# A change to a kernel

A Trainium2 kernel in Tile for eight cores. Each change is traced through the code before it is run; then its result is given, and at the end why.

## The inputs

From the reference program:

~~~python
kernel_name = 'mk_decoder_postln_d1_seqx_r4_12008f'
~~~

The reference program's inputs, by name, type and shape, before any split over the cores:

~~~text
x: bfloat16 [16, 256, 256]
ctx_1024: bfloat16 [16, 256, 256]
L0_attn_W_in: bfloat16 [1024, 256]
L0_attn_b_in: bfloat16 [1024]
L0_attn_conv_w: bfloat16 [512, 1, 4]
L0_attn_conv_b: bfloat16 [512]
L0_attn_W_ssm: bfloat16 [32, 512]
L0_attn_b_ssm: bfloat16 [32]
L0_attn_A: bfloat16 [32, 32]
L0_attn_Bv: bfloat16 [32]
L0_attn_Cv: bfloat16 [32]
L0_attn_Dv: bfloat16 [512]
L0_attn_W_out: bfloat16 [256, 512]
L0_attn_b_out: bfloat16 [256]
L0_xattn_Wq: bfloat16 [256, 256]
L0_xattn_bq: bfloat16 [256]
L0_xattn_Wk: bfloat16 [256, 256]
L0_xattn_bk: bfloat16 [256]
L0_xattn_Wv: bfloat16 [256, 256]
L0_xattn_bv: bfloat16 [256]
L0_xattn_Wo: bfloat16 [256, 256]
L0_xattn_bo: bfloat16 [256]
L0_ffn_Wr: bfloat16 [256, 8]
L0_ffn_W1: bfloat16 [8, 256, 1024]
L0_ffn_W2: bfloat16 [8, 1024, 256]
~~~

## The kernel

This version passes the check below.

~~~python
from concourse import mybir
import concourse.bass as bass
from concourse.replica_groups import get_cc_xor_peer_info
F32 = mybir.dt.float32
BF = mybir.dt.bfloat16
I32 = mybir.dt.int32
I16 = mybir.dt.int16
AF = mybir.ActivationFunctionType
OP = mybir.AluOpType
ET = mybir.EngineType
AX = mybir.AxisListType
EPS = 1e-5
CAP = 640.0
TINY = 2.0 ** -40
RZ_HI, RZ_LO = 1e20, 1e-30
def input_shard_spec():
    rows = (("core_a", "core_b", "hbm"), None, None)
    return {"x": rows, "ctx_1024": rows}
def kernel(tc, ins, outs):
    with tc.sbuf_pool(name="sb", bufs=1) as pool:
        with tc.manual_schedule(engines={ET.PE, ET.Activation, ET.DVE, ET.Pool}):
            _body(tc, ins, outs[0], pool)
def _body(tc, ins, out, pool):
    nc = tc.nc
    V, S, T, G, SY = nc.vector, nc.scalar, nc.tensor, nc.gpsimd, nc.sync
    m = "L0_attn_"
    a = "L0_xattn_"
    f = "L0_ffn_"
    def sb(shape, dt, name, **k):
        return pool.tile(shape, dt, name=name, **k)
    xf = ins["x"][:, :, :].flatten_outer_dims()
    cf = ins["ctx_1024"][:, :, :].flatten_outer_dims()
    ones = sb([128, 128], BF, "ones")
    V.memset(ones[:], 1.0)
    rows = sb([128, 2, 256], BF, "rows")
    V.memset(rows[:], 0.0)
    xT = sb([128, 2, 512], BF, "xT")
    SY.dma_start_transpose(out=xT[:], in_=xf)
    winT = sb([128, 2, 1024], BF, "winT")
    SY.dma_start_transpose(out=winT[:, :, 0:512], in_=ins[m + "W_in"][0:512, :])
    SY.dma_start_transpose(out=winT[:, :, 512:1024], in_=ins[m + "W_in"][512:1024, :])
    wssmT = sb([128, 4, 32], BF, "wssmT")
    SY.dma_start_transpose(out=wssmT[:], in_=ins[m + "W_ssm"][:, :])
    woutT = sb([128, 4, 512], BF, "woutT")
    SY.dma_start_transpose(out=woutT[:, :, 0:256], in_=ins[m + "W_out"][:, :])
    cwb = sb([128, 16], BF, "cwb")
    pra = sb([12, 128], BF, "pra")
    prb = sb([10, 128], BF, "prb")
    Aw = sb([32, 32], BF, "Aw")
    BC = sb([32, 3], BF, "BC")
    ident = sb([128, 128], BF, "ident")
    G.affine_select(out=ident[:], in_=ones[:], pattern=[[1, 128]], compare_op=OP.is_equal, fill=0.0,
                    base=0, channel_multiplier=-1)
    with nc.allow_non_contiguous_dma(reason="small parameters"):
        S.dma_start(out=Aw[:], in_=ins[m + "A"][:, :])
        G.dma_start(out=BC[:, 0:1], in_=ins[m + "Cv"][:].unsqueeze(1))
        S.dma_start(out=cwb[:].rearrange("p (c k) -> p c k", k=4),
                    in_=ins[m + "conv_w"][:, 0, :].rearrange("(c p) k -> p c k", p=128))
        S.dma_start(out=pra[0:8, :], in_=ins[m + "b_in"][:].rearrange("(c p) -> c p", p=128))
        S.dma_start(out=pra[8:12, :], in_=ins[m + "conv_b"][:].rearrange("(c p) -> c p", p=128))
        S.dma_start(out=rows[0:1, 0, :], in_=ins[m + "b_out"][:].unsqueeze(0))
        S.dma_start(out=rows[0:1, 1, :], in_=ins[a + "bo"][:].unsqueeze(0))
        G.dma_start(out=BC[:, 1:2], in_=ins[m + "Bv"][:].unsqueeze(1))
        G.dma_start(out=BC[:, 2:3], in_=ins[m + "b_ssm"][:].unsqueeze(1))
        G.dma_start(out=prb[0:4, :], in_=ins[m + "Dv"][:].rearrange("(c p) -> c p", p=128))
        G.dma_start(out=prb[4:6, :], in_=ins[a + "bq"][:].rearrange("(c p) -> c p", p=128))
        G.dma_start(out=prb[6:8, :], in_=ins[a + "bk"][:].rearrange("(c p) -> c p", p=128))
        G.dma_start(out=prb[8:10, :], in_=ins[a + "bv"][:].rearrange("(c p) -> c p", p=128))
    ctxT = sb([128, 2, 512], BF, "ctxT")
    SY.dma_start_transpose(out=ctxT[:], in_=cf)
    wT = {}
    for n in ("Wk", "Wv", "Wq", "Wo"):
        wT[n] = sb([128, 2, 256], BF, n + "T")
    SY.dma_start_transpose(out=wT["Wk"][:], in_=ins[a + "Wk"][:, :])
    xn = sb([128, 4, 256], BF, "xn")
    SY.dma_start(out=xn[:], in_=xf.rearrange("(j p) d -> p j d", p=128))
    for n in ("Wv", "Wq", "Wo"):
        SY.dma_start_transpose(out=wT[n][:], in_=ins[a + n][:, :])
    wr = sb([128, 2, 8], BF, "wr")
    SY.dma_start(out=wr[:], in_=ins[f + "Wr"][:, :].rearrange("(k p) e -> p k e", p=128))
    w1 = sb([128, 8, 2, 1024], BF, "w1")
    w2 = sb([128, 8, 8, 256], BF, "w2")
    for e in range(8):
        SY.dma_start(out=w1[:, e, :, :], in_=ins[f + "W1"][e, :, :].rearrange("(k p) f -> p k f", p=128))
        SY.dma_start(out=w2[:, e, :, :], in_=ins[f + "W2"][e, :, :].rearrange("(k p) d -> p k d", p=128))
    rank_a = nc.partition_id(engines=(ET.Activation, ET.SP))
    S.preload_act_table(AF.Silu)
    xhp = sb([128, 4, 2, 260], BF, "xhp")
    V.memset(xhp[:, :, :, 0:3], 0.0)
    vpad = sb([32, 388], BF, "vpad")
    V.memset(vpad[:, 0:131], 0.0)
    emask = sb([128, 2], F32, "emask")
    par = sb([128, 1], I32, "par")
    nhalf = sb([128, 2], F32, "nhalf")
    vaug = sb([128, 4, 16, 17], BF, "vaug")
    cwf = sb([128, 16], F32, "cwf")
    pr = sb([128, 22], F32, "pr")
    dg = sb([128, 16, 128], BF, "dg", tag="dg")
    xs = sb([128, 4, 512], BF, "xs")
    sg = sb([128, 4, 512], BF, "sg", tag="sg")
    g = sb([128, 4, 512], BF, "g", tag="g")
    ident2 = sb([128, 128], BF, "ident2")
    kT = sb([128, 2, 2, 512], BF, "kT")
    bob = sb([128, 256], BF, "bob")
    s = sb([128, 4], F32, "s")
    u = sb([128, 4, 32], BF, "u")
    kp = sb([128, 384], BF, "kp")
    bqk = sb([128, 6], F32, "bqk")
    bvb = sb([128, 2], BF, "bvb")
    bcf = sb([32, 3], F32, "bcf")
    vv = sb([32, 256], F32, "vv")
    pq = [sb([32, 2, 32], F32, f"pq{i}") for i in range(2)]
    x1 = sb([128, 4, 256], BF, "x1")
    x1T = sb([128, 2, 512], BF, "x1T")
    qT = sb([128, 2, 512], BF, "qT")
    pre1 = sb([128, 4, 256], F32, "pre1", tag="pre1")
    def ln_stats(src, mv, i):
        st = sb([128, 6], F32, "lnst", bufs=3)
        V.bn_stats(out=st[:], in_=src)
        V.bn_aggr(out=mv[i][:], in_=st[:])
        V.tensor_scalar(mv[i][:, 1:2], mv[i][:, 1:2], EPS, None, op0=OP.add)
        G.tensor_tensor(mv[i][:, 1:2], mv[i][:, 1:2], nhalf[:, 0:1], op=OP.pow)
    def ln_apply(dst, src, mv, i):
        V.tensor_scalar(dst, src, mv[i][:, 0:1], mv[i][:, 1:2], op0=OP.subtract, op1=OP.mult)
    def mv_tile(nm):
        return [sb([128, 2], F32, nm, bufs=4) for _ in range(2)]
    def ln1_stt(j, z):
        p = pre1[:, j, :]
        V.scalar_tensor_tensor(p, z[:, 0:256], s[:, j:j + 1], p, op0=OP.mult, op1=OP.add)
    def ln1_pre(j, z, mv):
        ln1_stt(j, z)
        ln_stats(pre1[:, j, :], mv, j % 2)
    def z_mm(j, ps):
        for c in range(4):
            T.matmul(ps[:], g[:, c, j * 128:j * 128 + 128], woutT[:, c, :], start=(c == 0), stop=(c == 3))
            if c == 2:
                T.matmul(ps[:, 256:512], ident2[:], xn[:, j, :], start=False, stop=False)
                T.matmul(ps[:, 256:512], ones[:], rows[:, 0, :], start=False, stop=False)
        S.activation(pre1[:, j, :], ps[:, 256:512], AF.Copy)
    def x1_tr(b, ps):
        for i in range(2):
            for k in range(2):
                T.transpose(ps[:, k * 256 + i * 128:k * 256 + i * 128 + 128], x1[:, 2 * b + i, k * 128:k * 128 + 128], ident[:])
    def q_mm(b, gi, ps):
        for k in range(2):
            T.matmul(ps, wT["Wq"][:, k, gi * 128:gi * 128 + 128], x1T[:, k, b * 256:b * 256 + 256], start=(k == 0), stop=(k == 1))
    def v_mm(j, ps):
        for k in range(2):
            T.matmul(ps, ctxT[:, k, j * 128:j * 128 + 128], wT["Wv"][:, k, :], start=(k == 0), stop=(k == 1))
    with tc.psum_pool(name="psf", bufs=1) as pf:
        def bank(name, dt=F32):
            return pf.tile([128, 512 if dt == F32 else 1024], dt, name=name, tag="p", bufs=8)
        def chain(i):
            n = 1 << i
            ps = bank("pw_ps")
            cur, nxt = pq[i % 2], pq[(i + 1) % 2]
            if n < 128:
                T.matmul(ps[0:32, 0:32], cur[:, 1, :], cur[:, 0, :], start=True, stop=True)
                T.matmul(ps[0:32, 32:64], cur[:, 0, :], cur[:, 1, :], start=True, stop=True)
            T.matmul(ps[0:32, 64:64 + n], cur[:, 1, :], vv[:, 0:n], start=True, stop=True)
            if n < 128:
                V.tensor_copy(nxt[:].rearrange("p a b -> p (a b)"), ps[0:32, 0:64])
            V.tensor_copy(vv[:, n:2 * n], ps[0:32, 64:64 + n])
        def diag(eng, c):
            for i in range(4 * c, 4 * c + 4):
                eng.tensor_scalar(dg[:, i, :], ident[:], cwf[:, i:i + 1], None, op0=OP.mult)
        def xh_mm(c):
            ps = bank("xh_ps")
            for k in range(2):
                T.matmul(ps[:], winT[:, k, c * 128:c * 128 + 128], xT[:, k, :], start=(k == 0), stop=(k == 1))
            dst = xhp[:, c, :, 3:259]
            if c % 2:
                S.activation(dst, ps[:].rearrange("p (b t) -> p b t", b=2), AF.Identity, bias=pr[:, c:c + 1])
            else:
                V.tensor_scalar(dst, ps[:].rearrange("p (b t) -> p b t", b=2), pr[:, c:c + 1], None, op0=OP.add)
        def gate(c):
            ps = bank("gt_ps")
            for k in range(2):
                T.matmul(ps[:], winT[:, k, 512 + c * 128:640 + c * 128], xT[:, k, :], start=(k == 0), stop=(k == 1))
            S.activation(sg[:, c, :], ps[:], AF.Silu, bias=pr[:, 4 + c:5 + c])
        def conv(c):
            ps = bank("cv_ps")
            for k in range(4):
                T.matmul(ps[:], dg[:, c * 4 + k, :], xhp[:, c, :, k:k + 256], start=(k == 0), stop=(k == 3))
            S.activation(xs[:, c, :], ps[:], AF.Silu, bias=pr[:, 8 + c:9 + c])
        cacc = sb([128, 2, 256], F32, "cacc")
        def convd(k):
            src, w = xhp[:, 3, :, k:k + 256], cwf[:, 12 + k:13 + k]
            if k == 0:
                V.tensor_scalar(cacc[:], src, w, None, op0=OP.mult)
            else:
                V.scalar_tensor_tensor(cacc[:], src, w, cacc[:], op0=OP.mult, op1=OP.add)
            if k == 3:
                S.activation(xs[:, 3, :], cacc[:].rearrange("p b t -> p (b t)"), AF.Silu, bias=pr[:, 11:12])
        def gmul(c):
            V.tensor_tensor(g[:, c, :], xs[:, c, :], sg[:, c, :], op=OP.mult)
        V.tensor_copy(pq[0][:, 1, :], Aw[:])
        V.transpose(pq[0][:, 0, :], pq[0][:, 1, :])
        V.tensor_copy(vv[:, 0:1], BC[:, 0:1])
        V.tensor_copy(cwf[:], cwb[:])
        wrm = bank("wrm")
        for i in range(28):
            T.matmul(wrm[:, 0:128], ones[:], ones[:], start=True, stop=True)
        chain(0)
        for i in range(5):
            T.matmul(wrm[:, 0:128], ones[:], ones[:], start=True, stop=True)
        ps = bank("pr_ps", BF)
        T.transpose(ps[:, 0:12], pra[:], ident[0:12, 0:12])
        V.tensor_copy(pr[:, 0:12], ps[:, 0:12])
        diag(G, 2)
        xh_mm(0)
        chain(1)
        xh_mm(1)
        diag(V, 0)
        xh_mm(2)
        xh_mm(3)
        chain(2)
        gate(0)
        diag(V, 1)
        chain(3)
        convd(0)
        convd(1)
        gate(1)
        conv(0)
        chain(4)
        gmul(0)
        convd(2)
        conv(1)
        chain(5)
        gmul(1)
        ps = bank("prb_ps", BF)
        T.transpose(ps[:, 0:10], prb[:], ident[0:10, 0:10])
        V.tensor_copy(pr[:, 12:22], ps[:, 0:10])
        G.tensor_scalar(ident2[:], ident[:], 2.0, None, op0=OP.mult)
        for c in range(4):
            G.tensor_scalar(woutT[:, c, 256:512], woutT[:, c, 0:256], pr[:, 12 + c:13 + c], None, op0=OP.mult)
        gate(2)
        chain(6)
        gate(3)
        convd(3)
        G.iota(par[:], [[0, 1]], base=0, channel_multiplier=1)
        G.memset(nhalf[:], -0.5)
        G.memset(bob[:], 0.0)
        G.memset(vaug[:, :, :, 16:17], 1.0)
        conv(2)
        chain(7)
        V.tensor_copy(bcf[:], BC[:])
        V.tensor_copy(bvb[:], pr[:, 20:22])
        V.tensor_scalar(vpad[:, 131:387], vv[:], bcf[:, 1:2], None, op0=OP.mult)
        gmul(3)
        gmul(2)
        S.preload_act_table(AF.Exp)
        V.tensor_scalar(par[:], par[:], 16, None, op0=OP.bitwise_and)
        V.tensor_scalar(emask[:, 1:2], par[:], 1.0 / 16, None, op0=OP.mult)
        V.tensor_scalar(emask[:, 0:1], emask[:, 1:2], -1.0, 1.0, op0=OP.mult, op1=OP.add)
        V.tensor_scalar(bqk[:, 0:2], pr[:, 16:18], 0.25, None, op0=OP.mult)
        for gi in range(2):
            V.tensor_scalar(bqk[:, 2 + 2 * gi:4 + 2 * gi], emask[:], pr[:, 18 + gi:19 + gi], None, op0=OP.mult)
        kps, kr, ups = [None, None], bank("kr_ps"), bank("u_ps")
        def k_mm(gi):
            kps[gi] = bank("k_ps")
            for k in range(2):
                T.matmul(kps[gi][:], wT["Wk"][:, k, gi * 128:gi * 128 + 128], ctxT[:, k, :], start=(k == 0), stop=(k == 1))
        def k_ev(gi, eo, eng):
            if eng is S:
                S.activation(kT[:, gi, eo, :], kps[gi][:], AF.Identity, scale=emask[:, eo:eo + 1],
                             bias=bqk[:, 2 + 2 * gi + eo:3 + 2 * gi + eo])
            else:
                V.tensor_scalar(kT[:, gi, eo, :], kps[gi][:], pr[:, 18 + gi:19 + gi], emask[:, eo:eo + 1], op0=OP.add, op1=OP.mult)
        def s_mm():
            for k1 in range(32):
                T.matmul(sps[:, 0:4], kp[:, 128 - 4 * k1:256 - 4 * k1], u[:, :, k1], start=(k1 == 0), stop=False)
            for k1 in range(32):
                T.matmul(sps[:, 1:4:2], kp[:, 256 - 4 * k1:384 - 4 * k1], u[:, 0::2, k1], start=False, stop=(k1 == 31))
            V.tensor_copy(s[:], sps[:, 0:4])
        def v_first():
            ps = bank("v_ps")
            for i in range(2):
                v_mm(i, ps[:, i * 256:i * 256 + 256])
            S.activation(vaug[:, 0:2, :, 0:16], ps[:].rearrange("p (j h d) -> p j h d", j=2, d=16), AF.Copy)
        def u_mm(cs):
            for c in cs:
                T.matmul(ups[0:32, :], wssmT[:, c, :], xs[:, c, :], start=(c == 0), stop=(c == 2))
        k_mm(0)
        u_mm((0, 1, 3))
        for k0 in range(4):
            T.matmul(kr[32 * k0:32 * k0 + 32, 0:384], ident[0:32, 0:32], vpad[:, 3 - k0:387 - k0], start=True, stop=True)
        S.activation(kp[:], kr[:, 0:384], AF.Copy)
        u_mm((2,))
        for k0 in range(4):
            dst = u[32 * k0:32 * k0 + 32, :, :].rearrange("p a b -> p (a b)")
            V.tensor_scalar(dst, ups[0:32, k0::4], bcf[:, 2:3], None, op0=OP.add)
        sps = bank("s_ps")
        zp = [bank("z_ps") for _ in range(4)]
        mva, mvb = mv_tile("mv1"), mv_tile("mv1")
        k_ev(0, 0, S)
        k_ev(0, 1, S)
        z_mm(0, zp[0])
        s_mm()
        z_mm(1, zp[1])
        k_mm(1)
        ln1_pre(0, zp[0], mva)
        ln1_pre(1, zp[1], mva)
        z_mm(2, zp[2])
        k_ev(1, 0, S)
        k_ev(1, 1, S)
        z_mm(3, zp[3])
        for j in (0, 1):
            ln_apply(x1[:, j, :], pre1[:, j, :], mva, j % 2)
        ln1_stt(2, zp[2])
        ps = bank("x1t_ps", BF)
        x1_tr(0, ps)
        V.tensor_copy(x1T[:, :, 0:256], ps[:, 0:512].rearrange("p (k t) -> p k t", k=2))
        ln1_stt(3, zp[3])
        v_first()
        qps = [bank("q_ps") for _ in range(2)]
        for gi in range(2):
            q_mm(0, gi, qps[gi][:, 0:256])
        S.activation(qT[:, 0, 0:256], qps[0][:, 0:256], AF.Identity, scale=0.25, bias=bqk[:, 0:1])
        V.tensor_scalar(qT[:, 1, 0:256], qps[1][:, 0:256], pr[:, 16 + 1:16 + 2], 0.25, op0=OP.add, op1=OP.mult)
        ln_stats(pre1[:, 2, :], mvb, 0)
        ln_stats(pre1[:, 3, :], mvb, 1)
    x2 = sb([128, 4, 256], BF, "x2")
    x2T = sb([128, 2, 512], BF, "x2T")
    osb = sb([128, 4, 256], BF, "osb")
    oT = sb([128, 4, 2, 128], BF, "oT")
    units = [(b, gi, eo, ra) for b in range(2) for gi in range(2) for eo in range(2) for ra in range(2)]
    tri = sb([128, 128], BF, "tri")
    G.affine_select(out=tri[:], in_=ones[:], pattern=[[1, 128]], compare_op=OP.is_gt, fill=0.0,
                    base=0, channel_multiplier=-1)
    epst = sb([128, 1], F32, "epst")
    G.memset(epst[:], EPS)
    iot = sb([128, 512], I16, "iot")
    G.iota(iot[:], [[1, 512]], base=0, channel_multiplier=0, allow_small_or_imprecise_dtypes=True)
    w8 = sb([128, 8], F32, "w8")
    G.iota(w8[:], [[-1, 8]], base=8, channel_multiplier=0, allow_small_or_imprecise_dtypes=True)
    xsT = sb([128, 2, 1024], BF, "xsT")
    G.memset(xsT[:, :, 512:1024], 0.0)
    ye7 = [sb([128, 512], BF, f"ye7{i}") for i in range(4)]
    ye = [sb([128, 2, 512], BF, f"ye{i}") for i in range(2)]
    for t in ye + ye7:
        G.memset(t[:], 0.0)
    msk = sb([128, 8, 8], F32, "msk")
    G.iota(msk[:], [[1, 8], [-1, 8]], base=0, channel_multiplier=0, allow_small_or_imprecise_dtypes=True)
    G.tensor_scalar(msk[:], msk[:], 0.0, None, op0=OP.is_gt)
    every = [[sb([128, n, 256], BF, f"every{j}{n}") for n in (3, 4)] for j in range(4)]
    every_t = [t[:] for ts in every for t in ts]
    for t in every_t:
        G.memset(t, 0.0)
    mk = sb([128, 8], F32, "mk")
    pid = G.partition_id()
    G.tensor_copy(mk[:].unsqueeze(1), msk[:, bass.ds(pid, 1), :])
    with tc.psum_pool(name="psa", bufs=1) as pa:
        def mm_ps(name, w, dt=F32):
            return pa.tile([128, 512 if dt == F32 else 1024], dt, name=name, tag=f"mm{w}", bufs=1)
        rza = sb([128, 4, 2, 8], F32, "rza")
        clp = sb([128, 4, 2, 8], F32, "clp")
        bad = sb([128, 4, 2, 8], F32, "bad")
        badc = sb([128, 1], BF, "badc")
        badi = sb([1, 1], I32, "badi")
        sct, pet, avt, mvs, wop, lgp = {}, {}, {}, {}, {}, {}
        def scores(i):
            b, gi, eo, ra = units[i]
            sct[i] = sc = pa.tile([128, 2, 512], F32, name="sc", tag="sc", bufs=2)
            for kt in range(2):
                for r2 in range(2):
                    q = slice(32 * (2 * ra + r2), 32 * (2 * ra + r2) + 32)
                    ks = slice(b * 256 + kt * 128, b * 256 + kt * 128 + 128)
                    T.matmul(sc[:, r2, kt * 256:kt * 256 + 256], kT[q, gi, eo, ks], qT[q, gi, b * 256:b * 256 + 256], start=True, stop=True)
        def expo(i):
            pet[i] = sb([128, 2, 512], BF, "pexp", bufs=3)
            S.activation(pet[i][:], sct[i][:], AF.Exp)
        def avmm(i):
            b, gi, eo, ra = units[i]
            if i % 4 == 0:
                avt[b, gi] = pa.tile([128, 512], F32, name="av", tag="av", bufs=2)
            for r2 in range(2):
                hh = 2 * (2 * ra + r2) + eo
                for qt in range(2):
                    for kt in range(2):
                        o = qt * 136 + hh * 17
                        T.matmul(avt[b, gi][:, o:o + 17], pet[i][:, r2, kt * 256 + qt * 128:kt * 256 + qt * 128 + 128],
                                 vaug[:, b * 2 + kt, gi * 8 + hh, :], start=(kt == 0), stop=(kt == 1))
        def warm(i, n):
            t = avt[i // 8, (i // 4) % 2]
            for _ in range(n):
                T.matmul(t[:, 272:480], ones[:], dg[:, 0:2, 0:104], start=True, stop=True)
        def post_norm(b, k, parts=1):
            avv = avt[b, k][:, 0:272].rearrange("p (q h d) -> p q h d", q=2, d=17)
            rz = rza[:, 2 * b + k, :, :]
            V.reciprocal(rz, avv[:, :, :, 16])
            n = 2 // parts
            for q in range(0, 2, n):
                V.tensor_tensor(osb[:, 2 * b + q:2 * b + q + n, k * 128:k * 128 + 128].rearrange("p q (h d) -> p q h d", d=16),
                                avv[:, q:q + n, :, 0:16], rz[:, q:q + n, :].unsqueeze(3).broadcast_to([128, n, 8, 16]), op=OP.mult)
        def post_ot(b, k, eng):
            ps = mm_ps("ot_ps", 1, BF)
            for i in range(2):
                T.transpose(ps[:, i * 128:i * 128 + 128], osb[:, 2 * b + i, k * 128:k * 128 + 128], ident[:])
            dst = oT[:, 2 * b:2 * b + 2, k, :]
            src = ps[:, 0:256].rearrange("p (j t) -> p j t", j=2)
            if eng is V:
                V.tensor_copy(dst, src)
            else:
                S.activation(dst, src, AF.Copy)
        def wo_part(b, i, ps, part, last):
            if part == 0:
                T.matmul(ps, ident[:], x1[:, 2 * b + i, :], start=True, stop=False)
            elif part == 1:
                T.matmul(ps, ones[:], bob[:], start=False, stop=False)
            else:
                T.matmul(ps, oT[:, 2 * b + i, part - 2, :], wT["Wo"][:, part - 2, :], start=False, stop=(part == 3 and last))
        def post_wo(b, parts):
            for part in parts:
                if part == 0:
                    mvs[b] = mv_tile("mv2")
                    wop[b] = ps = mm_ps("wo_ps", 0)
                    T.matmul(ps[:], ident[:], x1[:, 2 * b:2 * b + 2, :], start=True, stop=False)
                elif part == 1:
                    T.matmul(wop[b][:], ones[:], bob[:].unsqueeze(1).broadcast_to([128, 2, 256]), start=False, stop=False)
                else:
                    for i in range(2):
                        wo_part(b, i, wop[b][:, i * 256:i * 256 + 256], part, i == 1)
                    if part == 3:
                        for i in range(2):
                            ln_stats(wop[b][:, i * 256:i * 256 + 256], mvs[b], i)
        def post_x2(b):
            for i in range(2):
                ln_apply(x2[:, 2 * b + i, :], wop[b][:, i * 256:i * 256 + 256], mvs[b], i)
        def post_x2t(b, eng):
            ps = pa.tile([128, 1024], BF, name="x2t_ps", tag="av", bufs=2)
            for i in range(2):
                for k in range(2):
                    T.transpose(ps[:, k * 256 + i * 128:k * 256 + i * 128 + 128], x2[:, 2 * b + i, k * 128:k * 128 + 128], ident[:])
            dst, src = x2T[:, :, b * 256:b * 256 + 256], ps[:, 0:512].rearrange("p (k t) -> p k t", k=2)
            if eng is V:
                V.tensor_copy(dst, src)
            else:
                S.activation(dst, src, AF.Copy)
        def f_v(j):
            ps = mm_ps("vb_ps", 0)
            v_mm(j, ps[:, 0:256])
            V.tensor_copy(vaug[:, j, :, 0:16], ps[:, 0:256].rearrange("p (h d) -> p h d", d=16))
        def f_ln1():
            for j in (2, 3):
                ln_apply(x1[:, j, :], pre1[:, j, :], mvb, j % 2)
        def f_bo():
            ps = mm_ps("bo_ps", 0)
            for k in range(2):
                T.matmul(ps[0:1, 0:256], bvb[:, k:k + 1], wT["Wo"][:, k, :], start=(k == 0), stop=(k == 1))
            V.tensor_tensor(bob[0:1, :], ps[0:1, 0:256], rows[0:1, 1, :], op=OP.add)
        def f_x1t():
            ps = mm_ps("x1tb_ps", 1, BF)
            x1_tr(1, ps)
            V.tensor_copy(x1T[:, :, 256:512], ps[:, 0:512].rearrange("p (k t) -> p k t", k=2))
        def f_q(gi):
            ps = mm_ps("qb_ps", 1)
            q_mm(1, gi, ps[:, 0:256])
            V.tensor_scalar(qT[:, gi, 256:512], ps[:, 0:256], pr[:, 16 + gi:17 + gi], 0.25, op0=OP.add, op1=OP.mult)
        def safe_attention():
            nm = sb([128, 1], F32, "nm")
            qf, kf = qT[:].rearrange("p g t -> p (g t)"), kT[:].rearrange("p g e t -> p (g e t)")
            vf, of = vaug[:].rearrange("p j h d -> p (j h d)"), osb[:].rearrange("p j d -> p (j d)")
            rz = rza[:, 0, 0, :]
            rm = sb([128, 4], F32, "rm")
            for r in range(4):
                V.tensor_reduce(rm[:, r:r + 1], ident[:, 32 * r:32 * r + 32], AX.X, OP.add)
            with tc.For_i(0, 2) as b, tc.For_i(0, 2) as gi, tc.For_i(0, 2) as qt:
                at = pa.tile([128, 512], F32, name="av", tag="av", bufs=2)
                for hh in range(8):
                    pe = sb([128, 2, 512], BF, "pexp", bufs=3)
                    V.tensor_scalar(pe[:, 0, 256:384], qf[:, bass.ds(gi * 512 + b * 256 + qt * 128, 128)], rm[:, hh // 2:hh // 2 + 1],
                                    None, op0=OP.mult)
                    sc = pa.tile([128, 2, 512], F32, name="sc", tag="sc", bufs=2)
                    T.matmul(sc[:, 0, 0:256], pe[:, 0, 256:384],
                             kf[:, bass.ds(gi * 1024 + b * 256 + (hh % 2) * 512, 256)], start=True, stop=True)
                    V.tensor_reduce(nm[:], sc[:, 0, 0:256], AX.X, OP.max)
                    V.tensor_scalar(nm[:], nm[:], -1.0, None, op0=OP.mult)
                    S.activation(pe[:, 0, 0:256], sc[:, 0, 0:256], AF.Exp, bias=nm[:])
                    tp = mm_ps("tp_ps", 0, BF)
                    for kt in range(2):
                        T.transpose(tp[:, kt * 128:kt * 128 + 128], pe[:, 0, kt * 128:kt * 128 + 128], ident[:])
                    V.tensor_copy(pe[:, 1, 0:256], tp[:, 0:256])
                    for kt in range(2):
                        T.matmul(at[:, hh * 17:hh * 17 + 17], pe[:, 1, kt * 128:kt * 128 + 128],
                                 vf[:, bass.ds(b * 544 + gi * 136 + kt * 272 + hh * 17, 17)], start=(kt == 0), stop=(kt == 1))
                av = at[:, 0:136].rearrange("p (h d) -> p h d", d=17)
                V.reciprocal(rz, av[:, :, 16])
                V.tensor_tensor(of[:, bass.ds(b * 512 + qt * 256 + gi * 128, 128)].rearrange("p (h d) -> p h d", d=16), av[:, :, 0:16],
                                rz.unsqueeze(2).broadcast_to([128, 8, 16]), op=OP.mult)
            for b in range(2):
                for gi in range(2):
                    post_ot(b, gi, V)
                post_wo(b, range(4))
                post_x2(b)
                post_x2t(b, V)
        fill = {0: f_ln1, 1: lambda: f_v(2), 2: f_x1t, 3: lambda: f_v(3), 4: lambda: f_q(0), 5: lambda: (post_wo(0, (0,)), post_norm(0, 0)),
                6: lambda: f_q(1), 7: lambda: (post_ot(0, 0, V), post_wo(0, (1,))), 8: lambda: (post_norm(0, 1), post_wo(0, (2,))),
                9: lambda: post_ot(0, 1, V), 10: lambda: post_wo(0, (3,)), 11: lambda: (post_norm(1, 0), post_x2(0)),
                13: lambda: post_ot(1, 0, V)}
        nopad = (1, 3, 4, 5, 6, 7, 8, 10)
        scores(0)
        scores(1)
        f_bo()
        wps = mm_ps("wrm", 1)
        for _ in range(3):
            T.matmul(wps[:], ones[:], xT[:, 0, :], start=True, stop=True)
        for i in range(16):
            expo(i)
            if i + 2 < 16:
                scores(i + 2)
            avmm(i)
            warm(i, 0 if i in nopad else 2)
            if i in fill:
                fill[i]()
        def sc_ps(name, dt=F32):
            t = pa.tile([128, 2, 512] if dt == F32 else [128, 2, 1024], dt, name=name, tag="sc", bufs=2)
            return t[:, 0, :]
        S.preload_act_table(AF.Sqrt)
        post_norm(1, 1, 2)
        mvs[1] = mv = mv_tile("mv2")
        wo = [sc_ps("wo_ps") for _ in range(2)]
        for i in range(2):
            for part in range(3):
                wo_part(1, i, wo[i][:, 0:256], part, False)
        for i in range(2):
            ps = mm_ps("ot_ps", i, BF)
            T.transpose(ps[:, 0:128], osb[:, 2 + i, 128:256], ident[:])
            if i:
                V.tensor_copy(oT[:, 2 + i, 1, :], ps[:, 0:128])
            else:
                S.activation(oT[:, 2 + i, 1, :], ps[:, 0:128], AF.Copy)
        post_x2t(0, S)
        V.tensor_scalar(clp[:], rza[:], RZ_HI, RZ_LO, op0=OP.min, op1=OP.max)
        for i in range(2):
            wo_part(1, i, wo[i][:, 0:256], 3, True)
        warm(15, 10)
        def bns(i):
            V.bn_stats(out=st2[i][:], in_=wo[i][:, 0:256])
        def agg(i):
            V.bn_aggr(out=mv[i][:], in_=st2[i][:])
            S.activation(mv[i][:, 1:2], mv[i][:, 1:2], AF.Sqrt, bias=epst[:])
        def rec(i):
            V.reciprocal(mv[i][:, 1:2], mv[i][:, 1:2])
        def fin2(i):
            ln_apply(x2[:, 2 + i, :], wo[i][:, 0:256], mv, i)
            ps = mm_ps("x2t_ps", 1 - i, BF)
            for k in range(2):
                T.transpose(ps[:, k * 128:k * 128 + 128], x2[:, 2 + i, k * 128:k * 128 + 128], ident[:])
            dst, src = x2T[:, :, (2 + i) * 128:(2 + i) * 128 + 128], ps[:, 0:256].rearrange("p (k t) -> p k t", k=2)
            S.activation(dst, src, AF.Copy)
        st2 = [sb([128, 6], F32, "lnst", bufs=3) for _ in range(2)]
        bns(0)
        V.tensor_tensor(bad[:], rza[:], clp[:], op=OP.not_equal)
        agg(0)
        bns(1)
        V.tensor_reduce(badc[:], bad[:].rearrange("p a q h -> p (a q h)"), AX.X, OP.max)
        rec(0)
        agg(1)
        flp = mm_ps("flag_ps", 0)
        T.matmul(flp[0:1, 0:1], badc[:], ones[:, 0:1], start=True, stop=True)
        warm(15, 4)
        fin2(0)
        V.tensor_copy(badi[:], flp[0:1, 0:1])
        rec(1)
        fin2(1)
        warm(15, 2)
        flag = nc.values_load(badi[0:1, 0:1], engines=(ET.PE, ET.Activation, ET.DVE, ET.Pool, ET.SP), min_val=0, max_val=128,
                              skip_runtime_bounds_check_because="count of 128 flags")
        with tc.If(flag > 0):
            safe_attention()
    yT = sb([128, 2, 1024], BF, "yT", tag="dg")
    def bc8(t):
        return t.unsqueeze(2).broadcast_to([128, 4, 8])
    with tc.psum_pool(name="psm", bufs=1) as pm_:
        def f1_ps(name, dt=F32):
            return pm_.tile([128, 2, 512] if dt == F32 else [128, 2048], dt, name=name, tag="f1", bufs=3)
        def f2_ps(name, i, dt=F32):
            return pm_.tile([128, 512] if dt == F32 else [128, 1024], dt, name=name, tag=f"f2{i}", bufs=1)
        w8b = w8[:].unsqueeze(1).broadcast_to([128, 4, 8])
        wps = f1_ps("wps")
        def warm2(n):
            for _ in range(n):
                T.matmul(wps[:, 0, :], ones[:], qT[:, 0, :], start=True, stop=True)
        lgp = f2_ps("lg_ps", 0)
        for j in range(4):
            for k in range(2):
                T.matmul(lgp[:, j * 8:j * 8 + 8], x2T[:, k, j * 128:j * 128 + 128], wr[:, k, :], start=(k == 0), stop=(k == 1))
        lg = lgp[:, 0:32].rearrange("p (j e) -> p j e", e=8)
        mx = sb([128, 4], F32, "mx")
        V.tensor_reduce(mx[:], lg, AX.X, OP.max)
        dl = sb([128, 4, 8], F32, "dl")
        V.tensor_tensor(dl[:], lg, bc8(mx[:]), op=OP.subtract)
        e8 = sb([128, 4, 8], F32, "e8")
        V.scalar_tensor_tensor(e8[:], dl[:], 0.0, w8b, op0=OP.is_ge, op1=OP.mult)
        m8 = sb([128, 4], F32, "m8")
        V.tensor_reduce(m8[:], e8[:], AX.X, OP.max)
        oh = sb([128, 4, 8], BF, "oh")
        V.tensor_tensor(oh[:], e8[:], bc8(m8[:]), op=OP.is_equal)
        ltm = sb([128, 4, 8], BF, "ltm")
        V.tensor_tensor(ltm[:], w8b, bc8(m8[:]), op=OP.is_lt)
        el = sb([128, 4, 8], F32, "el")
        S.activation(el[:], dl[:], AF.Exp)
        warm2(4)
        rk = f1_ps("rk_ps")[:, 0, :]
        rc = f1_ps("rc_ps")[:, 0, :]
        T.matmul(rk[:, 0:32], tri[:], oh[:].rearrange("p j e -> p (j e)"), start=True, stop=False)
        for q in range(1, 4):
            T.matmul(rk[:, 8 * q:32], ones[:], oh[:, 0:4 - q, :].rearrange("p j e -> p (j e)"), start=False, stop=False)
        for j in range(4):
            T.matmul(rk[:, 0:32], ones[:], ltm[:, j, :].unsqueeze(1).broadcast_to([128, 4, 8]), start=False, stop=(j == 3))
        for j in range(4):
            T.matmul(rc[:, 0:8], ones[:], oh[:, j, :], start=(j == 0), stop=(j == 3))
        for j in range(4):
            T.matmul(rc[:, 8:16], ones[:], ltm[:, j, :], start=(j == 0), stop=(j == 3))
        ci = sb([1, 16], I32, "ci")
        cnt = sb([128, 8], F32, "cnt")
        S.activation(cnt[:], rc[:, 0:8], AF.Copy)
        S.preload_act_table(AF.Sqrt)
        rko = sb([128, 4, 8], F32, "rko")
        V.tensor_tensor(rko[:], rk[:, 0:32].rearrange("p (j e) -> p j e", e=8), oh[:], op=OP.mult)
        off = sb([128, 8], F32, "off")
        pos = sb([128, 4], F32, "pos")
        V.tensor_reduce(pos[:], rko[:], AX.X, OP.add)
        V.tensor_copy(off[:], rc[:, 8:16])
        P = sb([128, 4, 512], BF, "P", tag="sg")
        for j in range(4):
            (G if j == 3 else V).tensor_scalar(P[:, j, :], iot[:], pos[:, j:j + 1], None, op0=OP.is_equal)
            if j == 1:
                V.tensor_scalar(ci[:, 0:8], rc[0:1, 0:8], 1.0, None, op0=OP.max)
                V.tensor_copy(ci[:, 8:16], rc[0:1, 8:16])
        warm2(2)
        allc = sb([128, 8, 8], F32, "allc")
        with tc.collective(replica_groups=[list(range(8))], shared_outs=[allc[:]], sems=1) as cc:
            (recv,) = cc.sems
            cc.remote_dma_broadcast_einops(allc[:], cnt[:], remote_sem=recv, repeat="R p f -> S p R f")
            cc.wait_inc(recv, 16, acquire=[allc[:]])
        x1t = f1_ps("xs_ps")
        xps = [f2_ps("xs_ps", 0)[:], x1t[:, 0, 0:256], f2_ps("xs_ps", 1)[:, 0:256]]
        for j, k in ((0, 0), (0, 1), (1, 0), (1, 1), (2, 0), (3, 0), (2, 1), (3, 1)):
            for g in ((0,), (1, 2))[k]:
                T.matmul(xps[g], x2[:, j, k * 128:k * 128 + 128], P[:, j, (0, 0, 256)[g]:(512, 256, 512)[g]], start=(j == 0), stop=(j == 3))
        why = "expert counts of 512 tokens, clamped to at least 1, and their prefix sums"
        regs = {}
        for eng, et in ((S, ET.Activation), (T, ET.PE), (G, ET.Pool), (V, ET.DVE)):
            src = ci[0:1, 8:16] if eng is G else ci[0:1, 0:16] if eng is V else ci[0:1, 0:8]
            _, regs[et] = nc.values_load_multi_w_load_instructions(
                src, engines=(et,), min_val=0, max_val=512, skip_runtime_bounds_check_because=why)
        nPE, nACT, nDVE = [list(regs[e])[0:8] for e in (ET.PE, ET.Activation, ET.DVE)]
        ofs = list(regs[ET.DVE])[8:16]
        ofp = list(regs[ET.Pool])
        sT = [T.shape_register(e) for e in range(8)]
        sS = [S.shape_register(e) for e in range(8)]
        sV = [V.shape_register(e) for e in range(8)]
        for h in range(2):
            es = range(4 * h, 4 * h + 4)
            T.move_shape([sT[e] for e in es], [[(1, nPE[e])] for e in es])
            S.move_shape([sS[e] for e in es], [[(1, nACT[e]), (512, 2)] for e in es])
            V.move_shape([sV[e] for e in es], [[(1, nDVE[e]), (512, 2)] for e in es])
        sS1 = [S.shape_register(8 + e) for e in range(8)]
        for h in range(2):
            es = range(4 * h, 4 * h + 4)
            S.move_shape([sS1[e] for e in es], [[(1, nACT[e])] for e in es])
        V.tensor_copy(xsT[:, 0, 0:512], xps[0])
        for g in (1, 2):
            S.activation(xsT[:, 1, g * 256 - 256:g * 256], xps[g], AF.Copy)
        PT = sb([128, 4, 512], BF, "PT", tag="g")
        def pt_part(st):
            ptp = f1_ps("PT_ps", BF)
            for j in range(4):
                T.transpose(ptp[:, j * 128:j * 128 + 128], P[:, j, st * 128:st * 128 + 128], ident[:])
            V.tensor_copy(PT[:, st, :], ptp[:, 0:512])
        pt_part(0)
        xe = [sb([128, 2, 512], BF, f"xe{i}") for i in range(4)]
        he = [sb([128, 8, 512], BF, f"he{i}") for i in range(2)]
        def xin(e, k):
            return xsT[:, k, 0:512] if e == 0 else xe[e % 4][:, k, :]
        def load_x(e, eng, o):
            eng.tensor_copy(xe[e % 4][:], xsT[:, :, bass.ds(o[e], 512)])
        def ffn1(e, q):
            ps = f1_ps("f1")
            for i in range(2):
                ft = 2 * q + i
                for k in range(2):
                    T.matmul(ps[:, i, :].shape_from_register(sT[e]), w1[:, e, k, ft * 128:ft * 128 + 128],
                             xin(e, k).shape_from_register(sT[e]), start=(k == 0), stop=(k == 1))
            hv = he[e % 2][:, 2 * q:2 * q + 2, :]
            if q % 2:
                V.tensor_scalar(hv.shape_from_register(sV[e]), ps[:].shape_from_register(sV[e]), 0.0, None, op0=OP.max)
            else:
                S.activation(hv.shape_from_register(sS[e]), ps[:].shape_from_register(sS[e]), AF.Relu)
        def ffn2(e, dm):
            ps = f2_ps("f2", dm)
            for ft in range(8):
                T.matmul(ps[:].shape_from_register(sT[e]), w2[:, e, ft, dm * 128:dm * 128 + 128],
                         he[e % 2][:, ft, :].shape_from_register(sT[e]), start=(ft == 0), stop=(ft == 7))
            dst = yT[:, dm, 0:512] if e == 0 else ye7[2 * e + dm - 12][:] if e >= 6 else ye[e % 2][:, dm, :]
            S.activation(dst.shape_from_register(sS1[e]), ps[:].shape_from_register(sS1[e]), AF.Copy)
        def ycopy(e):
            if e >= 6:
                for k in range(2):
                    V.tensor_copy(yT[:, k, bass.ds(ofs[e], 512)], ye7[2 * e + k - 12][:])
            elif e > 0:
                V.tensor_copy(yT[:, :, bass.ds(ofs[e], 512)], ye[e % 2][:])
        cx = sb([128, 4], F32, "cx")
        cy = sb([128, 4], F32, "cy")
        dc = sb([128, 4, 128], BF, "dc")
        cap = {n: sb(sh, F32, n) for n, sh in dict(sz=[128, 4], pm=[128, 4], ge=[128, 8], gm=[128, 8, 8], gt=[128, 4, 8],
                                                   gr=[128, 4], kept=[128, 4], ep=[128, 4]).items()}
        def capacity(part):
            sz, pm, ge, gm, gt, gr, kept, ep = [cap[n] for n in ("sz", "pm", "ge", "gm", "gt", "gr", "kept", "ep")]
            if part == 0:
                V.tensor_reduce(sz[:], el[:], AX.X, OP.add)
                V.reciprocal(pm[:], sz[:])
                G.tensor_tensor(gm[:], allc[:], mk[:].unsqueeze(2).broadcast_to([128, 8, 8]), op=OP.mult)
            elif part == 1:
                V.tensor_reduce(ge[:], gm[:].rearrange("p r e -> p e r"), AX.X, OP.add)
                G.tensor_tensor(ge[:], ge[:], off[:], op=OP.subtract)
                G.tensor_tensor(gt[:], oh[:], ge[:].unsqueeze(1).broadcast_to([128, 4, 8]), op=OP.mult)
            elif part == 2:
                V.tensor_reduce(gr[:], gt[:], AX.X, OP.add)
                G.tensor_tensor(gr[:], gr[:], pos[:], op=OP.add)
                G.tensor_scalar(kept[:], gr[:], CAP, None, op0=OP.is_lt)
                G.tensor_scalar(cx[:], kept[:], -1.0, 2.0, op0=OP.mult, op1=OP.add)
                G.tensor_tensor(cy[:], kept[:], pm[:], op=OP.mult)
                G.tensor_scalar(cy[:], cy[:], TINY, None, op0=OP.max)
            else:
                V.reciprocal(cy[:], cy[:])
                V.tensor_tensor(cx[:], cx[:], cy[:], op=OP.mult)
                G.tensor_tensor(ep[:], cy[:], cy[:], op=OP.mult)
                G.tensor_scalar(ep[:], ep[:], EPS, None, op0=OP.mult)
                for j in range(4):
                    G.tensor_scalar(dc[:, j, :], ident[:], cx[:, j:j + 1], None, op0=OP.mult)
        ups = []
        def un_x(j):
            ups.append((f1_ps("un_ps")[:, 0, :] if j < 2 else f2_ps("un_ps", j - 2))[:, 0:256])
            T.matmul(ups[j], dc[:, j, :], x2[:, j, :], start=True, stop=False)
        load_x(1, V, ofs)
        for q in range(4):
            ffn1(0, q)
        load_x(2, V, ofs)
        load_x(3, G, ofp)
        load_x(4, G, ofp)
        for e in range(8):
            n = e + 1
            if n < 8:
                ffn1(n, 0)
                ffn1(n, 1)
            ycopy(e - 1)
            if n < 8:
                ffn1(n, 2)
            ffn2(e, 0)
            if n < 8:
                ffn1(n, 3)
            ffn2(e, 1)
            if e == 0:
                pt_part(1)
            if 5 <= e + 4 < 8:
                load_x(e + 4, G, ofp)
            if 1 <= e <= 4:
                capacity(e - 1)
        ys = sb([128, 4, 256], BF, "ys")
        ptps = [f1_ps("PT_ps", BF) for _ in range(2)]
        for i in range(2):
            for j in range(4):
                T.transpose(ptps[i][:, j * 128:j * 128 + 128], P[:, j, (2 + i) * 128:(2 + i) * 128 + 128], ident[:])
        yp = [f2_ps("y_ps", 0, BF), f2_ps("y_ps", 1, BF)]
        yp01 = yp[0][:, 0:512]
        yp23 = yp[1][:, 0:512]
        yp = [yp[h][:, i * 256:i * 256 + 256] for h in range(2) for i in range(2)]
        for k in range(2):
            V.tensor_copy(yT[:, k, bass.ds(ofs[7], 512)], ye7[2 + k][:])
            for st in range(4):
                T.transpose(yp[st][:, k * 128:k * 128 + 128], yT[:, k, st * 128:st * 128 + 128], ident[:])
        V.tensor_copy(PT[:, 2, :], ptps[0][:, 0:512])
        S.activation(PT[:, 3, :], ptps[1][:, 0:512], AF.Copy)
        V.tensor_copy(ys[:, 0:2, :].rearrange("p s d -> p (s d)"), yp01)
        S.activation(ys[:, 2, :], yp[2], AF.Copy)
        V.tensor_copy(ys[:, 3, :], yp[3])
        un_x(0)
        un_x(1)
        fin = sb([128, 4, 256], BF, "fin")
        of = out[:, :, :].flatten_outer_dims().rearrange("(r j p) d -> p r j d", r=8, p=128)
        with tc.collective(replica_groups=[list(range(8))], shared_outs=every_t, sems=8) as cc:
            def send(js):
                for arm in tc.SwitchCoreId([ET.Pool], n=128):
                    r = arm.logical % 8
                    if r == 0:
                        if js[0] == 0:
                            cc.wait_entry_barrier(synchronizes=every_t)
                    else:
                        p = get_cc_xor_peer_info(arm.logical, r, node_id_4=arm.node_id_4)
                        for j in js:
                            cc.remote_dma(every[j][r // 4][:, (r - 1) % 4 if r < 4 else r - 4, :], fin[:, j, :], remote_sem=cc.sems[2 * j + r // 4], pid=p.peer_pid,
                                          routing_id=p.peer_routing_id, dma_engine_mask=p.peer_dma_mask)
            def recv(j, g):
                for arm in tc.SwitchCoreId([ET.Pool], n=128):
                    if arm.logical % 8 == 0:
                        tot = sum(bin(get_cc_xor_peer_info(arm.logical + q, q, node_id_4=arm.node_id_4).peer_dma_mask).count("1")
                                  for q in ((1, 2, 3), (4, 5, 6, 7))[g])
                        cc.wait_inc(cc.sems[2 * j + g], tot, acquire=[every[j][g][:]])
            mv3 = [sb([128, 3], F32, f"mv3{j}") for j in range(4)]
            st3 = [sb([128, 6], F32, f"st3{j}") for j in range(4)]
            def un(j):
                for st in range(4):
                    T.matmul(ups[j], PT[:, st, j * 128:j * 128 + 128], ys[:, st, :], start=False, stop=(st == 3))
            def bns(j):
                V.bn_stats(out=st3[j][:], in_=ups[j])
            def agg(j):
                V.bn_aggr(out=mv3[j][:, 0:2], in_=st3[j][:])
            def root(j):
                S.activation(mv3[j][:, 1:2], mv3[j][:, 1:2], AF.Sqrt, bias=cap["ep"][:, j:j + 1])
            def rec(j):
                V.reciprocal(mv3[j][:, 1:2], mv3[j][:, 1:2])
                if j in (1, 2):
                    V.tensor_scalar(mv3[j][:, 2:3], mv3[j][:, 0:1], mv3[j][:, 1:2], -1.0, op0=OP.mult, op1=OP.mult)
            def apply(j):
                if j in (1, 2):
                    S.activation(fin[:, j, :], ups[j], AF.Identity, scale=mv3[j][:, 1:2], bias=mv3[j][:, 2:3])
                else:
                    V.tensor_scalar(fin[:, j, :], ups[j], mv3[j][:, 0:1], mv3[j][:, 1:2], op0=OP.subtract, op1=OP.mult)
            un(0)
            un(1)
            for i in range(2):
                un_x(2 + i)
                un(2 + i)
            for step, j in ((bns, 0), (agg, 0), (root, 0), (bns, 1), (rec, 0), (agg, 1), (root, 1), (apply, 0), (rec, 1), (apply, 1), (bns, 2),
                            (agg, 2), (root, 2), (bns, 3), (agg, 3), (root, 3), (rec, 2), (apply, 2), (rec, 3), (apply, 3)):
                step(j)
            send((0, 1, 2, 3))
            order = ((0, 0), (1, 0), (0, 1), (1, 1), (2, 0), (3, 0), (2, 1), (3, 1))
            for j, g in order:
                recv(j, g)
            with tc.If(rank_a == 0):
                for i, (j, g) in enumerate(order):
                    for o in {0: (0, 1), 3: (3,)}.get(i, ()):
                        SY.dma_start(out=of[:, 0, o, :], in_=fin[:, o, :])
                    SY.dma_start(out=of[:, 1 + 3 * g:4 + 4 * g, j, :], in_=every[j][g][:])
                S.dma_start(out=of[:, 0, 2, :], in_=fin[:, 2, :])
~~~

## The check

Each version is built for the chip and then run in the instruction-level simulator with its race detector on. The run must end, and the outputs must be finite and agree with the reference within bounds. A version can fail by a data race, a semaphore race, a deadlock, NaN or inf, wrong values, a read of memory that it has not written, or a refusal by the build. The simulator fills memory that was never written with NaN and refuses most reads of bytes that still belong to an earlier tile. Tile gives a tile its slot at its first write; tiles of one tag take their slots in the order in which the code first writes them, while other ready work may be reordered; a deadlock over slots is found when the kernel is built. The race detector takes semaphore waits and drains, with what follows from them, as order. Queue order serves between TensorE's matmuls and transposes, except in the row-tile case below; on another engine it does not order a compute instruction's write after an earlier compute instruction's read, whatever the distance. It also counts as data races, when nothing orders them, two engines on one PSUM bank and 32-partition quadrant, reads included; two matmuls from different row tiles of one tiling mode into one bank and quadrant; and two Pool instructions in which different Q7 cores both read or both write the same 16 partitions, the cores being counted from each operand's start partition. A wait on an engine's compute instruction covers its earlier compute instructions. Most reads of SBUF or PSUM bytes last written under another tensor's name are refused, padding included.

## Change 1, to the kernel above

~~~diff
--- before.py
+++ after.py
@@ -125,8 +125,7 @@
     def mv_tile(nm):
         return [sb([128, 2], F32, nm, bufs=4) for _ in range(2)]
     def ln1_stt(j, z):
-        p = pre1[:, j, :]
-        V.scalar_tensor_tensor(p, z[:, 0:256], s[:, j:j + 1], p, op0=OP.mult, op1=OP.add)
+        V.scalar_tensor_tensor(pre1[:, j, :], z[:, 0:256], s[:, j:j + 1], z[:, 256:512], op0=OP.mult, op1=OP.add)
     def ln1_pre(j, z, mv):
         ln1_stt(j, z)
         ln_stats(pre1[:, j, :], mv, j % 2)
@@ -136,7 +135,6 @@
             if c == 2:
                 T.matmul(ps[:, 256:512], ident2[:], xn[:, j, :], start=False, stop=False)
                 T.matmul(ps[:, 256:512], ones[:], rows[:, 0, :], start=False, stop=False)
-        S.activation(pre1[:, j, :], ps[:, 256:512], AF.Copy)
     def x1_tr(b, ps):
         for i in range(2):
             for k in range(2):
~~~

### Trace

1. Hunk one, in `ln1_stt`: the fourth operand of `V.scalar_tensor_tensor` changes from `p` (the SBUF tile `pre1[:, j, :]`, fp32) to `z[:, 256:512]`. Here `z` is `zp[j]`, a PSUM bank of tag "p". The output stays `pre1[:, j, :]`. Hunk two, in `z_mm`: the line `S.activation(pre1[:, j, :], ps[:, 256:512], AF.Copy)` goes. No tag, pool, shape or semaphore line is edited.

2. Who writes the newly read bytes? For j=0, `z_mm(0, zp[0])` issues c=0 as `T.matmul(ps[:], ..., woutT[:, 0, :], start=True, stop=False)` over columns 0 to 511, then c=1 and c=2, then the `ident2` and `rows` matmuls on columns 256:512, then c=3 with stop=True over all 512. Columns 256:512 are therefore complete when the last matmul of `z_mm(0)` ends. For j=3 the writes are the same on `zp[3]`. `ln1_stt` already needed 0:256 of that last matmul, so the wait on TensorE covers both halves. No unwritten PSUM is read.

3. Who writes `pre1` before its first read? Formerly ScalarE wrote it and VectorE accumulated in place. Now `scalar_tensor_tensor` writes all 256 columns of `pre1[:, j, :]` before `ln_stats` and `ln_apply` read them. For j=0 `ln1_pre(0, zp[0], mva)` does so; for j=3 `ln1_stt(3, zp[3])` precedes `ln_stats(pre1[:, 3, :], mvb, 1)`. Every byte has a writer under the same name.

4. Does losing the ScalarE read open a bank conflict or a slot cycle? The bank `zp[j]` formerly had two readers, ScalarE and then VectorE; now VectorE alone reads it. The VectorE read also followed the copy, through `pre1`, so the last reader that releases the slot is the same instruction as before. Later tiles of tag "p" (`x1t_ps`, `v_ps`, `q_ps`) still follow a release by `ln1_stt`. The first-write order of the tag is unaltered: kr, u, s, z0 and so on keep their places. `z_mm(1)` writes another bank, so TensorE does not meet the VectorE read of `zp[0]`. No removed line carried an explicit wait, and Tile draws the semaphores. Neither a race nor a deadlock comes out of this.

5. Shapes and arithmetic: out is [128, 256] fp32, in0 `z[:, 0:256]` is [128, 256], the scalar `s[:, j:j + 1]` is [128, 1] in SBUF, and in1 is [128, 256]. The intended result z1*s + z2 is algebraically what the old pair of lines gave. The two slices are 1 KiB each, side by side in one 2 KiB bank, fp32 and aligned.

6. Is the operand pair legal? After the edit both tensor inputs, `z[:, 0:256]` and `z[:, 256:512]`, lie in PSUM. The Trainium skill's page "PSUM — Partial Sum Buffer" says that a VectorE instruction may have no more than one tensor input from PSUM, and that with two the chip reads the second as zeros without reporting an error. A pointer scalar does not count towards the limit, but `z[:, 256:512]` is a full tensor input, and `scalar_tensor_tensor` is not among the excepted match-value pairs. The exemption therefore does not apply. The removed ScalarE copy was exactly what kept the instruction to one PSUM input.

7. Does another line in the kernel move one half to SBUF? `pre1` appears only as output now, and `z` is passed unaltered as `zp[0]` to `zp[3]`. All four calls, in `ln1_pre(0)`, `ln1_pre(1)`, `ln1_stt(2)` and `ln1_stt(3)`, have the same two PSUM inputs. Nothing closes it.

8. If such an instruction reached hardware, in1 would be zero: `pre1` would become s*z1 alone, without the gated Dv term, 2*xn and b_out. LayerNorm would then turn a different row into `x1`, and everything downstream would be finite but wrong. Whether the builder refuses the pair first is not shown in the printed lines; the rule concerns operand memory, known when the instruction is made, so a build check meets it before any value exists.

9. Weighing: ordering, slots, initialisation and shapes all hold. The one fault is certain on every schedule, being a rule on operands. The forecast is a refusal by the build at the first `ln1_stt`; wrong values are the next likeliest outcome if no check stands there.

Verdict before the run: the build refuses it (chance of passing: 8 in 100).

### Result

The version was refused by the build.

~~~text
AssertionError: scalar_tensor_tensor: in0 and in1 cannot both be in PSUM; an instruction reads at most one non-scalar input from PSUM (copy one to SBUF first)
~~~

## Trying a fix

Step 6 of the trace found this fault. The message's `in0` is `z[:, 0:256]` and its `in1` is `z[:, 256:512]`, both in PSUM. A repair needs at most one PSUM tensor per instruction; two VectorE steps through `pre1` give that without restoring the removed ScalarE copy.

~~~diff
--- before.py
+++ after.py
@@ -126,5 +126,6 @@
         return [sb([128, 2], F32, nm, bufs=4) for _ in range(2)]
     def ln1_stt(j, z):
-        V.scalar_tensor_tensor(pre1[:, j, :], z[:, 0:256], s[:, j:j + 1], z[:, 256:512], op0=OP.mult, op1=OP.add)
+        V.tensor_scalar(pre1[:, j, :], z[:, 0:256], s[:, j:j + 1], None, op0=OP.mult)
+        V.tensor_tensor(pre1[:, j, :], pre1[:, j, :], z[:, 256:512], op=OP.add)
     def ln1_pre(j, z, mv):
         ln1_stt(j, z)
~~~

The first instruction reads `z[:, 0:256]` with an SBUF pointer scalar; the second reads `pre1` from SBUF and `z[:, 256:512]` from PSUM. Each has one PSUM tensor, and all four calls use this helper. The fp32 product and sum are those of the passing kernel. No tile is added, and VectorE stays the last reader of each bank. The new write and read of `pre1` is a dependence that Tile orders, as for `cacc`. Little risk remains. Chance of passing: 95 in 100.

The patched version passed the check.

The run confirms that the split clears the refusal and that the rest of the kernel passes; the patched version was not run on a chip. The patch cures the fault: each VectorE instruction of `ln1_stt` now reads one PSUM tensor, and the ScalarE copy stays removed. It gives up the single fused instruction, so VectorE has two per row block, the second updating `pre1` in place. All four calls use the mended helper, and no other place needs mending.

## Why change 1 failed

The deciding rule stands in the message and in the Trainium skill's page "PSUM — Partial Sum Buffer": a VectorE instruction may take one tensor input from PSUM, pointer scalars left out. Before the change, `S.activation(pre1[:, j, :], ps[:, 256:512], AF.Copy)` put the second half into SBUF, and the in-place form read it there.

On a chip. The build refuses this version, so no program exists and nothing reaches a chip.

The trace in hindsight. The forecast was right. Step 6 decided it. Step 8 left open whether the builder refuses the pair first; the message settles that.

Step 4 is false in "kr, u, s, z0 and so on keep their places": after `k_mm(0)`, `u_mm((0, 1, 3))` writes `ups` before `kr`, and `z_mm(0, zp[0])` comes before `s_mm()`, so the order is u, kr, z0, s. The order is the same before and after the change, so its conclusion stands. The same step's claim that `x1t_ps`, `v_ps` and `q_ps` follow a release by `ln1_stt` does not hold of all their slots. Before `x1t_ps` the code has already placed the last reads of `u_ps` and `kr_ps`, and the tiles written after those two (four `z_ps`, `s_ps` and the second `k_ps`) need six of the eight slots, so `x1t_ps` and `v_ps` need no slot that `ln1_stt` releases. Step 7's "`pre1` appears only as output now" holds for the `scalar_tensor_tensor` instruction alone and is false of the kernel: `ln_stats` and `ln_apply` still read it, as step 3 says. Step 8's account of zeros and wrong rows was not run.

To carry over. When a change removes a copy out of PSUM and feeds the PSUM slice straight to a VectorE instruction, count that instruction's non-scalar PSUM inputs; two slices of one bank are two inputs.
